# A change to a kernel

A Trainium2 kernel in raw Bass. Each change is traced through the code before it is run; then its result is given, and at the end why.

## The inputs

From the reference program:

~~~python
kernel_name = 'mk_dlrm_tower_d1_rec_r8_48d76f'
~~~

The reference program's inputs, by name, type and shape:

~~~text
dense_ctx: float32 [1024, 16]
ids: int32 [1024, 40]
tbl_0: float32 [1250, 64]
tbl_1: float32 [1250, 64]
tbl_2: float32 [1250, 64]
tbl_3: float32 [1000, 64]
tbl_4: float32 [125000, 64]
tbl_5: float32 [125000, 64]
tbl_6: float32 [1250, 64]
tbl_7: float32 [125000, 64]
tbl_8: float32 [1250, 64]
tbl_9: float32 [12500, 64]
tbl_10: float32 [12500, 64]
tbl_11: float32 [1250, 64]
tbl_12: float32 [12500, 64]
tbl_13: float32 [1000, 64]
tbl_14: float32 [12500, 64]
tbl_15: float32 [12500, 64]
tbl_16: float32 [12500, 64]
tbl_17: float32 [1000, 64]
tbl_18: float32 [12500, 64]
tbl_19: float32 [1000, 64]
tbl_20: float32 [1250, 64]
tbl_21: float32 [1000, 64]
tbl_22: float32 [1250, 64]
tbl_23: float32 [1250, 64]
tbl_24: float32 [1250, 64]
tbl_25: float32 [1250, 64]
tbl_26: float32 [1250, 64]
tbl_27: float32 [1000, 64]
tbl_28: float32 [1250, 64]
tbl_29: float32 [1250, 64]
tbl_30: float32 [1000, 64]
tbl_31: float32 [1250, 64]
tbl_32: float32 [1250, 64]
tbl_33: float32 [1250, 64]
tbl_34: float32 [1000, 64]
tbl_35: float32 [1250, 64]
tbl_36: float32 [1250, 64]
tbl_37: float32 [1000, 64]
tbl_38: float32 [1000, 64]
tbl_39: float32 [1000, 64]
W_top1: float32 [796, 512]
b_top1: float32 [512]
W_top2: float32 [512, 256]
b_top2: float32 [256]
W_top3: float32 [256, 1]
L0_rec_kernel: float32 [64, 780, 64]
~~~

## The kernel

This version passes the check below.

~~~python
from contextlib import ExitStack
import numpy as np
import concourse.bass as bass
from concourse import mybir
P = 128
FIELDS, EMBED, BATCH = 40, 64, 1024
DENSE, HID1, HID2 = 16, 512, 256
BLOCKS = FIELDS // 2
HALF = 512
HALVES = BATCH // HALF
BTILES = BATCH // P
QUAD = 4
GROUP = 16 * QUAD
CHUNK = 4
STEP_COLS = 2 * P
RAW_RING, X_RING, Y_RING = 4, 2, 8
R_RING, HL_RING = 3, 2
def pair_index(i, j):
    return i * (2 * FIELDS - i - 1) // 2 + (j - i - 1)
def plan():
    steps, tiles = [], []
    for n in range(BLOCKS):
        if n % 2:
            steps.append(("diag", n, n, len(tiles)))
            tiles.append([(2 * n - 2, 2 * n - 1), (2 * n, 2 * n + 1)])
        for m in range(n):
            steps.append(("full", n, m, len(tiles)))
            tiles.append([(2 * m, 2 * n), (2 * m + 1, 2 * n)])
            tiles.append([(2 * m, 2 * n + 1), (2 * m + 1, 2 * n + 1)])
    return steps, tiles
STEPS, TILES = plan()
NSTEPS, NTILES = len(STEPS), len(TILES)
CHUNKS = NSTEPS // CHUNK
QUADS = -(-NTILES // QUAD)
GROUPS = -(-NTILES // GROUP)
DENSE_ROW = P - DENSE
SEL = 32 - 2
assert NSTEPS % CHUNK == 0
def z_row(q):
    return q // GROUP, 32 * (q % QUAD) + 2 * ((q % GROUP) // QUAD)
def turn_steps():
    first = [next((s for s, x in enumerate(STEPS) if x[1] == n), 0) for n in range(BLOCKS)]
    out = [0, 0]
    for n in range(2, BLOCKS):
        ahead = 0 if n <= 6 else 2
        out.append(first[n] - ahead)
    return out
TURN = turn_steps()
def build(nc, dense_t, ids, tables, w1, b1, w2, b2, w3, kstream, consts, out):
    F32, F32R, I32 = mybir.dt.float32, mybir.dt.float32r, mybir.dt.int32
    ALU, ACT = mybir.AluOpType, mybir.ActivationFunctionType
    with ExitStack() as ctx:
        def sb(name, shape, dt=F32):
            return ctx.enter_context(nc.sbuf_tensor(name, shape, dt))
        def sem(name):
            return ctx.enter_context(nc.semaphore(name))
        cst = sb("cst", [P, P + SEL + 32])
        ident = cst[:, 0:P]
        sel = cst[:, P:P + SEL + 32]
        idx = sb("idx", [P, BTILES, FIELDS], I32)
        raw = sb("raw", [P, RAW_RING, BTILES, P])
        emb = sb("emb", [P, BLOCKS, BATCH])
        diag_emb = sb("diag_emb", [P, BATCH])
        x = sb("x", [P, X_RING, 2, BATCH], F32R)
        k_raw = sb("k_raw", [P, R_RING, CHUNK, STEP_COLS])
        k_hi = sb("k_hi", [P, HL_RING, CHUNK, STEP_COLS], F32R)
        k_lo = sb("k_lo", [P, HL_RING, CHUNK, STEP_COLS], F32R)
        y = sb("y", [P, Y_RING, BATCH])
        z = sb("z", [P, GROUPS, BATCH])
        w3_sb = sb("w3_sb", [P, HID2 // P])
        b1_sb = sb("b1_sb", [P, HID1 // P])
        b2_sb = sb("b2_sb", [P, HID2 // P])
        out_sb = y[0:1, 0, :]
        w1_sb = raw[:, :, :, :].rearrange("p r t c -> p (r t c)")[:, 0:GROUPS * HID1].rearrange(
            "p (g n) -> p g n", g=GROUPS)
        w2_sb = emb[:, BLOCKS - 1, :].rearrange("p (k n) -> p k n", n=HID2)
        h1 = emb[:, 0:HID1 // P, :]
        h2 = emb[:, HID1 // P:HID1 // P + HID2 // P, :]
        prod = [ctx.enter_context(nc.psum_tensor(f"prod{i}", [P, BATCH], F32)) for i in range(2)]
        zsum = ctx.enter_context(nc.psum_tensor("zsum", [P, BATCH], F32))
        turned = ctx.enter_context(nc.psum_tensor("turned", [P, BATCH], F32))
        idx_in = sem("idx_in")
        const_in = sem("const_in")
        small_in = sem("small_in")
        w1_in = sem("w1_in")
        w2_in = sem("w2_in")
        gathered = [sem(f"gathered{i}") for i in range(RAW_RING)]
        k_in = [sem(f"k_in{i}") for i in range(R_RING)]
        khi_ready = sem("khi_ready")
        klo_ready = sem("klo_ready")
        block_turned = sem("block_turned")
        emb_ready = sem("emb_ready")
        block_saved = sem("block_saved")
        xhi_ready = sem("xhi_ready")
        xlo_ready = sem("xlo_ready")
        prod_ready = sem("prod_ready")
        y_ready = sem("y_ready")
        quad_summed = sem("quad_summed")
        z_saved = sem("z_saved")
        h_acc = sem("h_acc")
        h_ready = sem("h_ready")
        out_done = sem("out_done")
        def steps_tiles(s):
            return STEPS[s][3] if s < NSTEPS else NTILES
        def tiles_before_block(n):
            return next((STEPS[s][3] for s in range(NSTEPS) if STEPS[s][1] >= n), NTILES)
        block = ctx.enter_context(nc.Block())
        @block.sync
        def _(sp):
            sp.dma_start(idx[:, :, :], ids.rearrange("(t p) f -> p t f", p=P)).then_inc(idx_in, 16)
            sp.dma_start(cst[:, :], consts).then_inc(const_in, 16)
            for c in range(CHUNKS):
                if c >= R_RING:
                    sp.wait_ge(klo_ready, c - R_RING + 1)
                for h in range(2):
                    sp.dma_start(k_raw[64 * h:64 * h + 64, c % R_RING, :, :],
                                 kstream[:, c, :, :]).then_inc(k_in[c % R_RING], 16)
                if c == 2:
                    sp.dma_start(z[DENSE_ROW:P, GROUPS - 1, :], dense_t).then_inc(small_in, 16)
                    sp.dma_start(w3_sb[:, :], w3).then_inc(small_in, 16)
                    sp.dma_start(b1_sb[:, :], b1).then_inc(small_in, 16)
                    sp.dma_start(b2_sb[:, :], b2).then_inc(small_in, 16)
            sp.wait_ge(block_turned, BLOCKS)
            sp.dma_start(w1_sb, w1).then_inc(w1_in, 16)
            sp.wait_ge(xlo_ready, 2 * BLOCKS)
            sp.dma_start(w2_sb, w2).then_inc(w2_in, 16)
            sp.wait_ge(h_ready, 2 * (HID1 // P + HID2 // P) + HALVES)
            sp.dma_start(out, out_sb).then_inc(out_done, 16)
            sp.wait_ge(out_done, 16)
        @block.gpsimd
        def _(pool):
            pool.wait_ge(idx_in, 16)
            for n in range(BLOCKS):
                if n >= RAW_RING:
                    pool.wait_ge(block_turned, n - RAW_RING + 1)
                for t in range(BTILES):
                    for f in range(2):
                        pool.indirect_dma_start(
                            raw[:, n % RAW_RING, t, EMBED * f:EMBED * (f + 1)], None, tables[2 * n + f],
                            bass.IndirectOffsetOnAxis(ap=idx[:, t, 2 * n + f:2 * n + f + 1], axis=0),
                        ).then_inc(gathered[n % RAW_RING], 16)
        @block.tensor
        def _(pe):
            pe.wait_ge(const_in, 16)
            def turn(n):
                pe.wait_ge(gathered[n % RAW_RING], 16 * 2 * BTILES * (n // RAW_RING + 1))
                if n:
                    pe.wait_ge(block_saved, n)
                for t in range(BTILES):
                    last = pe.transpose(turned[:, P * t:P * (t + 1)], raw[:, n % RAW_RING, t, :], ident)
                last.then_inc(block_turned, 1)
            def product(q, passes):
                if q >= 2:
                    pe.wait_ge(y_ready, q - 1)
                acc = prod[q % 2]
                for i, (w, mov) in enumerate(passes):
                    for h in range(HALVES):
                        last = pe.matmul(acc[:, HALF * h:HALF * (h + 1)], w, mov[:, HALF * h:HALF * (h + 1)],
                                         start=(i == 0), stop=(i == len(passes) - 1))
                last.then_inc(prod_ready, 1)
            def reduce_quad(k):
                tiles = range(QUAD * k, min(QUAD * (k + 1), NTILES))
                g, slot = QUAD * k // GROUP, (QUAD * k % GROUP) // QUAD
                if slot == 0 and g:
                    pe.wait_ge(z_saved, g)
                pe.wait_ge(y_ready, tiles[-1] + 1)
                for h in range(HALVES):
                    for q in tiles:
                        c = 32 * (q % QUAD)
                        last = pe.matmul(zsum[c:c + 32, HALF * h:HALF * (h + 1)],
                                         sel[:, SEL - 2 * slot:SEL - 2 * slot + 32],
                                         y[:, q % Y_RING, HALF * h:HALF * (h + 1)],
                                         start=(slot == 0), stop=(q + QUAD >= min(NTILES, GROUP * (g + 1))),
                                         tile_position=(0, c))
                last.then_inc(quad_summed, 1)
            turn(0)
            turn(1)
            quads = 0
            for s, (kind, n, m, q) in enumerate(STEPS):
                for nn in range(2, BLOCKS):
                    if TURN[nn] == s:
                        turn(nn)
                c = s // CHUNK
                if s % CHUNK == 0:
                    pe.wait_ge(klo_ready, c + 1)
                if s == 0 or STEPS[s - 1][1] != n:
                    pe.wait_ge(xlo_ready, 2 * n + 2)
                hi, lo = (k[:, c % HL_RING, s % CHUNK, :] for k in (k_hi, k_lo))
                if kind == "full":
                    for f in range(2):
                        cols = slice(P * f, P * (f + 1))
                        mov = x[:, n % X_RING, f, :]
                        product(q + f, [(hi[:, cols], mov), (lo[:, cols], mov)])
                else:
                    passes = []
                    for f in range(2):
                        cols = slice(P * f, P * (f + 1))
                        mov = x[:, (n - 1 + f) % X_RING, 1, :]
                        passes += [(hi[:, cols], mov), (lo[:, cols], mov)]
                    product(q, passes)
                done = steps_tiles(s + 1)
                while QUAD * (quads + 1) <= done - 2:
                    reduce_quad(quads)
                    quads += 1
            while quads < QUADS:
                reduce_quad(quads)
                quads += 1
            pe.wait_ge(small_in, 16 * 4)
            pe.wait_ge(w1_in, 16)
            pe.wait_ge(w2_in, 16)
            banks = [prod[0][:, 0:HALF], prod[0][:, HALF:], prod[1][:, 0:HALF], prod[1][:, HALF:]]
            accs = 0
            def layer(w, src, rows, h, k_tiles, out_rows, need):
                nonlocal accs
                pe.wait_ge(*need)
                if accs >= 4:
                    pe.wait_ge(h_ready, accs - 3)
                for k in range(k_tiles):
                    last = pe.matmul(banks[accs % 4][0:out_rows, :], w[:, k, rows],
                                     src[:, k, HALF * h:HALF * (h + 1)], start=(k == 0), stop=(k == k_tiles - 1))
                last.then_inc(h_acc, 1)
                accs += 1
            for h in range(HALVES):
                for m in range(HID1 // P):
                    layer(w1_sb, z, slice(P * m, P * (m + 1)), h, GROUPS, P, (z_saved, GROUPS))
            for h in range(HALVES):
                for m in range(HID2 // P):
                    layer(w2_sb, h1, slice(P * m, P * (m + 1)), h, HID1 // P, P, (h_ready, HID1 // P * (h + 1)))
            w3_v = w3_sb[:, :].rearrange("p (k o) -> p k o", o=1)
            for h in range(HALVES):
                layer(w3_v, h2, slice(0, 1), h, HID2 // P, 1, (h_ready, 2 * HID1 // P + HID2 // P * (h + 1)))
        @block.scalar
        def _(act):
            def split_k(c):
                act.wait_ge(k_in[c % R_RING], 32 * (c // R_RING + 1))
                if c >= HL_RING:
                    act.wait_ge(prod_ready, steps_tiles(CHUNK * (c - HL_RING + 1)))
                act.copy(k_hi[:, c % HL_RING, :, :], k_raw[:, c % R_RING, :, :]).then_inc(khi_ready, 1)
            def save_block(n):
                act.wait_ge(block_turned, n + 1)
                if n >= X_RING:
                    act.wait_ge(prod_ready, tiles_before_block(n - 1) + (n % 2 == 0))
                act.copy(emb[:, n, :], turned[:, :]).then_inc(emb_ready, 1)
                for f in range(2):
                    rows = slice(64 * f, 64 * f + 64)
                    act.copy(x[rows, n % X_RING, f, :], turned[rows, :]).then_inc(xhi_ready, 1)
                r = slice(64 * (n % 2), 64 * (n % 2) + 64)
                if n >= 2 and n % 2 == 0:
                    act.wait_ge(y_ready, tiles_before_block(n - 1) + 1)
                act.copy(diag_emb[r, :], turned[0:64, :]).then_inc(block_saved, 1)
            def save_z(g):
                act.wait_ge(quad_summed, min(GROUP // QUAD * (g + 1), QUADS))
                rows = P if g < GROUPS - 1 else DENSE_ROW
                act.copy(z[0:rows, g, :], zsum[0:rows, :]).then_inc(z_saved, 1)
            split_k(0)
            split_k(1)
            save_block(0)
            save_block(1)
            groups = 0
            for s in range(NSTEPS):
                if s % CHUNK == 2 and s // CHUNK + 1 >= 2 and s // CHUNK + 1 < CHUNKS:
                    split_k(s // CHUNK + 1)
                for nn in range(2, BLOCKS):
                    if TURN[nn] == s:
                        save_block(nn)
                while groups < GROUPS - 1 and GROUP * (groups + 1) <= steps_tiles(s + 1) - 4:
                    save_z(groups)
                    groups += 1
            while groups < GROUPS:
                save_z(groups)
                groups += 1
            banks = [prod[0][:, 0:HALF], prod[0][:, HALF:], prod[1][:, 0:HALF], prod[1][:, HALF:]]
            accs = 0
            for dst, bias, mtiles in ((h1, b1_sb, HID1 // P), (h2, b2_sb, HID2 // P)):
                for h in range(HALVES):
                    for m in range(mtiles):
                        act.wait_ge(h_acc, accs + 1)
                        act.activation(dst[:, m, HALF * h:HALF * (h + 1)], banks[accs % 4], ACT.Relu,
                                       bias=bias[:, m:m + 1]).then_inc(h_ready, 1)
                        accs += 1
            for h in range(HALVES):
                act.wait_ge(h_acc, accs + 1)
                act.copy(out_sb[:, HALF * h:HALF * (h + 1)], banks[accs % 4][0:1, :]).then_inc(h_ready, 1)
                accs += 1
        @block.vector
        def _(dve):
            def split_k(c):
                dve.wait_ge(khi_ready, c + 1)
                dve.tensor_tensor(k_lo[:, c % HL_RING, :, :], k_raw[:, c % R_RING, :, :],
                                  k_hi[:, c % HL_RING, :, :].bitcast(F32), ALU.subtract).then_inc(klo_ready, 1)
            def save_block(n):
                for f in range(2):
                    a, b = slice(64 * f, 64 * f + 64), slice(64 - 64 * f, 128 - 64 * f)
                    dve.wait_ge(emb_ready, n + 1)
                    dve.wait_ge(xhi_ready, 2 * n + f + 1)
                    dve.tensor_tensor(x[b, n % X_RING, f, :], emb[a, n, :], x[a, n % X_RING, f, :].bitcast(F32),
                                      ALU.subtract).then_inc(xlo_ready, 1)
            def multiply(q, e):
                dve.wait_ge(prod_ready, q + 1)
                if q >= Y_RING:
                    dve.wait_ge(quad_summed, (q - Y_RING) // QUAD + 1)
                dve.tensor_tensor(y[:, q % Y_RING, :], prod[q % 2][:, :], e, ALU.mult).then_inc(y_ready, 1)
            split_k(0)
            split_k(1)
            save_block(0)
            save_block(1)
            for s, (kind, n, m, q) in enumerate(STEPS):
                if s % CHUNK == 2 and s // CHUNK + 1 >= 2 and s // CHUNK + 1 < CHUNKS:
                    split_k(s // CHUNK + 1)
                for nn in range(2, BLOCKS):
                    if TURN[nn] == s:
                        save_block(nn)
                if kind == "full":
                    dve.wait_ge(emb_ready, m + 1)
                    for f in range(2):
                        multiply(q + f, emb[:, m, :])
                else:
                    dve.wait_ge(block_saved, n + 1)
                    multiply(q, diag_emb[:, :])
def kernel(**inputs):
    import concourse.bacc as bacc
    from concourse.bass_utils import run_bass_kernel_spmd
    a = {k: np.asarray(v) for k, v in inputs.items()}
    K = a["L0_rec_kernel"]
    kstream = np.zeros((EMBED, NSTEPS, 2, 2, EMBED), K.dtype)
    for s, (kind, n, m, q) in enumerate(STEPS):
        if kind == "full":
            for f in range(2):
                for r in range(2):
                    kstream[:, s, f, r] = K[:, pair_index(*TILES[q + f][r])]
        else:
            for f in range(2):
                kstream[:, s, f, f] = K[:, pair_index(*TILES[q][f])]
    kstream = kstream.reshape(EMBED, CHUNKS, CHUNK, STEP_COLS)
    W1 = a["W_top1"]
    w1 = np.zeros((P, GROUPS, HID1), W1.dtype)
    for q, pairs in enumerate(TILES):
        g, row = z_row(q)
        for r in range(2):
            w1[row + r, g] = W1[pair_index(*pairs[r])]
    w1[DENSE_ROW:, GROUPS - 1] = W1[-DENSE:]
    consts = np.zeros((P, P + SEL + 32), np.float32)
    consts[:, 0:P] = np.eye(P, dtype=np.float32)
    for r in range(2):
        consts[64 * r:64 * r + 64, P + SEL + r] = 1.0
    def chunks(w, n):
        return np.ascontiguousarray(w.reshape(n, P, -1).transpose(1, 0, 2))
    arrays = {
        "dense_t": np.ascontiguousarray(a["dense_ctx"].T),
        "ids": a["ids"],
        "w1": w1,
        "b1": np.ascontiguousarray(a["b_top1"].reshape(-1, P).T),
        "w2": chunks(a["W_top2"], HID1 // P),
        "b2": np.ascontiguousarray(a["b_top2"].reshape(-1, P).T),
        "w3": np.ascontiguousarray(a["W_top3"].reshape(-1, P).T),
        "kstream": kstream,
        "consts": consts,
    }
    for f in range(FIELDS):
        arrays[f"tbl_{f}"] = a[f"tbl_{f}"]
    nc = bacc.Bacc("TRN2", target_bir_lowering=False, num_devices=1)
    h = {k: nc.dram_tensor(k, v.shape, mybir.dt.from_np(v.dtype), kind="ExternalInput").ap()
         for k, v in arrays.items()}
    out = nc.dram_tensor("out", (BATCH, 1), mybir.dt.float32, kind="ExternalOutput").ap()
    build(nc, h["dense_t"], h["ids"], [h[f"tbl_{f}"] for f in range(FIELDS)], h["w1"], h["b1"], h["w2"],
          h["b2"], h["w3"], h["kstream"], h["consts"], out.rearrange("b o -> o b"))
    got = run_bass_kernel_spmd(nc, [arrays], core_ids=[0])
    return got.results[0]["out"]
~~~

## The check

Each version is built for the chip and then run in the instruction-level simulator with its race detector on. The run must end, and the outputs must be finite and agree with the reference within bounds. A version can fail by a data race, a semaphore race, a deadlock, NaN or inf, wrong values, a read of memory that it has not written, or a refusal by the build. The simulator fills memory that was never written with NaN and refuses most reads of bytes that still belong to an earlier tile. The race detector takes semaphore waits and drains, with what follows from them, as order. Queue order serves between TensorE's matmuls and transposes, except in the row-tile case below; on another engine it does not order a compute instruction's write after an earlier compute instruction's read, whatever the distance. It also counts as data races, when nothing orders them, two engines on one PSUM bank and 32-partition quadrant, reads included; two matmuls from different row tiles of one tiling mode into one bank and quadrant; and two Pool instructions in which different Q7 cores both read or both write the same 16 partitions, the cores being counted from each operand's start partition. A wait on an engine's compute instruction covers its earlier compute instructions. Most reads of SBUF or PSUM bytes last written under another tensor's name are refused, padding included.

## Change 1, to the kernel above

~~~diff
--- before.py
+++ after.py
@@ -38,14 +38,33 @@
 assert NSTEPS % CHUNK == 0
 def z_row(q):
     return q // GROUP, 32 * (q % QUAD) + 2 * ((q % GROUP) // QUAD)
+def sum_place(i):
+    return QUAD * (i // HALVES) + QUAD + 1 + 2 * (i % HALVES)
+AHEAD = 4
+X_POOL = 8
 def turn_steps():
     first = [next((s for s, x in enumerate(STEPS) if x[1] == n), 0) for n in range(BLOCKS)]
     out = [0, 0]
     for n in range(2, BLOCKS):
-        ahead = 0 if n <= 6 else 2
+        ahead = 0 if n <= 6 else 2 if n < X_POOL else AHEAD
         out.append(first[n] - ahead)
     return out
 TURN = turn_steps()
+K_POOL = 8
+X_POOL = 8
+CALM = 36
+PER_STEP = 2
+def gather_plan():
+    out = [[] for _ in range(NSTEPS)]
+    units = [(n, t, f) for n in range(RAW_RING, BLOCKS) for t in range(BTILES) for f in range(2)]
+    for s in range(NSTEPS):
+        while units and TURN[units[0][0] - RAW_RING] <= s and (s < CALM or len(out[s]) < PER_STEP):
+            out[s].append(units.pop(0))
+    assert not units
+    for s, us in enumerate(out):
+        assert all(s < TURN[n] or s < CALM for n, _, _ in us)
+    return out
+GATHERS = gather_plan()
 def build(nc, dense_t, ids, tables, w1, b1, w2, b2, w3, kstream, consts, out):
     F32, F32R, I32 = mybir.dt.float32, mybir.dt.float32r, mybir.dt.int32
     ALU, ACT = mybir.AluOpType, mybir.ActivationFunctionType
@@ -95,7 +114,7 @@
         xlo_ready = sem("xlo_ready")
         prod_ready = sem("prod_ready")
         y_ready = sem("y_ready")
-        quad_summed = sem("quad_summed")
+        half_summed = sem("half_summed")
         z_saved = sem("z_saved")
         h_acc = sem("h_acc")
         h_ready = sem("h_ready")
@@ -127,18 +146,40 @@
             sp.wait_ge(h_ready, 2 * (HID1 // P + HID2 // P) + HALVES)
             sp.dma_start(out, out_sb).then_inc(out_done, 16)
             sp.wait_ge(out_done, 16)
+        def split_weights(eng, c):
+            eng.wait_ge(khi_ready, c + 1)
+            eng.tensor_tensor(k_lo[:, c % HL_RING, :, :], k_raw[:, c % R_RING, :, :],
+                              k_hi[:, c % HL_RING, :, :].bitcast(F32), ALU.subtract).then_inc(klo_ready, 1)
+        def split_block(eng, n):
+            eng.wait_ge(emb_ready, n + 1)
+            for f in range(2):
+                a, b = slice(64 * f, 64 * f + 64), slice(64 - 64 * f, 128 - 64 * f)
+                eng.wait_ge(xhi_ready, 2 * n + f + 1)
+                eng.tensor_tensor(x[b, n % X_RING, f, :], emb[a, n, :], x[a, n % X_RING, f, :].bitcast(F32),
+                                  ALU.subtract).then_inc(xlo_ready, 1)
         @block.gpsimd
         def _(pool):
+            def gather(n, t, f):
+                pool.indirect_dma_start(
+                    raw[:, n % RAW_RING, t, EMBED * f:EMBED * (f + 1)], None, tables[2 * n + f],
+                    bass.IndirectOffsetOnAxis(ap=idx[:, t, 2 * n + f:2 * n + f + 1], axis=0),
+                ).then_inc(gathered[n % RAW_RING], 16)
             pool.wait_ge(idx_in, 16)
-            for n in range(BLOCKS):
-                if n >= RAW_RING:
-                    pool.wait_ge(block_turned, n - RAW_RING + 1)
+            for n in range(RAW_RING):
                 for t in range(BTILES):
                     for f in range(2):
-                        pool.indirect_dma_start(
-                            raw[:, n % RAW_RING, t, EMBED * f:EMBED * (f + 1)], None, tables[2 * n + f],
-                            bass.IndirectOffsetOnAxis(ap=idx[:, t, 2 * n + f:2 * n + f + 1], axis=0),
-                        ).then_inc(gathered[n % RAW_RING], 16)
+                        gather(n, t, f)
+            for s in range(NSTEPS):
+                c = s // CHUNK + 1
+                if s % CHUNK == 2 and max(2, K_POOL) <= c < CHUNKS:
+                    split_weights(pool, c)
+                for nn in range(max(2, X_POOL), BLOCKS):
+                    if TURN[nn] == s:
+                        split_block(pool, nn)
+                for n, t, f in GATHERS[s]:
+                    if (t, f) == (0, 0):
+                        pool.wait_ge(block_turned, n - RAW_RING + 1)
+                    gather(n, t, f)
         @block.tensor
         def _(pe):
             pe.wait_ge(const_in, 16)
@@ -158,24 +199,28 @@
                         last = pe.matmul(acc[:, HALF * h:HALF * (h + 1)], w, mov[:, HALF * h:HALF * (h + 1)],
                                          start=(i == 0), stop=(i == len(passes) - 1))
                 last.then_inc(prod_ready, 1)
-            def reduce_quad(k):
+            def reduce_quad(k, h):
                 tiles = range(QUAD * k, min(QUAD * (k + 1), NTILES))
                 g, slot = QUAD * k // GROUP, (QUAD * k % GROUP) // QUAD
                 if slot == 0 and g:
-                    pe.wait_ge(z_saved, g)
+                    pe.wait_ge(z_saved, HALVES * (g - 1) + h + 1)
                 pe.wait_ge(y_ready, tiles[-1] + 1)
-                for h in range(HALVES):
-                    for q in tiles:
-                        c = 32 * (q % QUAD)
-                        last = pe.matmul(zsum[c:c + 32, HALF * h:HALF * (h + 1)],
-                                         sel[:, SEL - 2 * slot:SEL - 2 * slot + 32],
-                                         y[:, q % Y_RING, HALF * h:HALF * (h + 1)],
-                                         start=(slot == 0), stop=(q + QUAD >= min(NTILES, GROUP * (g + 1))),
-                                         tile_position=(0, c))
-                last.then_inc(quad_summed, 1)
+                for q in tiles:
+                    c = 32 * (q % QUAD)
+                    last = pe.matmul(zsum[c:c + 32, HALF * h:HALF * (h + 1)],
+                                     sel[:, SEL - 2 * slot:SEL - 2 * slot + 32],
+                                     y[:, q % Y_RING, HALF * h:HALF * (h + 1)],
+                                     start=(slot == 0), stop=(q + QUAD >= min(NTILES, GROUP * (g + 1))),
+                                     tile_position=(0, c))
+                last.then_inc(half_summed, 1)
+            def reduce_due(q, sums):
+                while sum_place(sums) == q:
+                    reduce_quad(sums // HALVES, sums % HALVES)
+                    sums += 1
+                return sums
             turn(0)
             turn(1)
-            quads = 0
+            sums = 0
             for s, (kind, n, m, q) in enumerate(STEPS):
                 for nn in range(2, BLOCKS):
                     if TURN[nn] == s:
@@ -191,6 +236,7 @@
                         cols = slice(P * f, P * (f + 1))
                         mov = x[:, n % X_RING, f, :]
                         product(q + f, [(hi[:, cols], mov), (lo[:, cols], mov)])
+                        sums = reduce_due(q + f, sums)
                 else:
                     passes = []
                     for f in range(2):
@@ -198,13 +244,10 @@
                         mov = x[:, (n - 1 + f) % X_RING, 1, :]
                         passes += [(hi[:, cols], mov), (lo[:, cols], mov)]
                     product(q, passes)
-                done = steps_tiles(s + 1)
-                while QUAD * (quads + 1) <= done - 2:
-                    reduce_quad(quads)
-                    quads += 1
-            while quads < QUADS:
-                reduce_quad(quads)
-                quads += 1
+                    sums = reduce_due(q, sums)
+            while sums < HALVES * QUADS:
+                reduce_quad(sums // HALVES, sums % HALVES)
+                sums += 1
             pe.wait_ge(small_in, 16 * 4)
             pe.wait_ge(w1_in, 16)
             pe.wait_ge(w2_in, 16)
@@ -222,7 +265,7 @@
                 accs += 1
             for h in range(HALVES):
                 for m in range(HID1 // P):
-                    layer(w1_sb, z, slice(P * m, P * (m + 1)), h, GROUPS, P, (z_saved, GROUPS))
+                    layer(w1_sb, z, slice(P * m, P * (m + 1)), h, GROUPS, P, (z_saved, HALVES * (GROUPS - 1) + h + 1))
             for h in range(HALVES):
                 for m in range(HID2 // P):
                     layer(w2_sb, h1, slice(P * m, P * (m + 1)), h, HID1 // P, P, (h_ready, HID1 // P * (h + 1)))
@@ -248,10 +291,13 @@
                 if n >= 2 and n % 2 == 0:
                     act.wait_ge(y_ready, tiles_before_block(n - 1) + 1)
                 act.copy(diag_emb[r, :], turned[0:64, :]).then_inc(block_saved, 1)
-            def save_z(g):
-                act.wait_ge(quad_summed, min(GROUP // QUAD * (g + 1), QUADS))
+            def last_sum(i):
+                return HALVES * (min(GROUP // QUAD * (i // HALVES + 1), QUADS) - 1) + i % HALVES
+            def save_z(i):
+                g, h = i // HALVES, slice(HALF * (i % HALVES), HALF * (i % HALVES + 1))
+                act.wait_ge(half_summed, last_sum(i) + 1)
                 rows = P if g < GROUPS - 1 else DENSE_ROW
-                act.copy(z[0:rows, g, :], zsum[0:rows, :]).then_inc(z_saved, 1)
+                act.copy(z[0:rows, g, h], zsum[0:rows, h]).then_inc(z_saved, 1)
             split_k(0)
             split_k(1)
             save_block(0)
@@ -263,10 +309,10 @@
                 for nn in range(2, BLOCKS):
                     if TURN[nn] == s:
                         save_block(nn)
-                while groups < GROUPS - 1 and GROUP * (groups + 1) <= steps_tiles(s + 1) - 4:
+                while groups < HALVES * GROUPS and sum_place(last_sum(groups)) < steps_tiles(s + 1):
                     save_z(groups)
                     groups += 1
-            while groups < GROUPS:
+            while groups < HALVES * GROUPS:
                 save_z(groups)
                 groups += 1
             banks = [prod[0][:, 0:HALF], prod[0][:, HALF:], prod[1][:, 0:HALF], prod[1][:, HALF:]]
@@ -284,32 +330,22 @@
                 accs += 1
         @block.vector
         def _(dve):
-            def split_k(c):
-                dve.wait_ge(khi_ready, c + 1)
-                dve.tensor_tensor(k_lo[:, c % HL_RING, :, :], k_raw[:, c % R_RING, :, :],
-                                  k_hi[:, c % HL_RING, :, :].bitcast(F32), ALU.subtract).then_inc(klo_ready, 1)
-            def save_block(n):
-                for f in range(2):
-                    a, b = slice(64 * f, 64 * f + 64), slice(64 - 64 * f, 128 - 64 * f)
-                    dve.wait_ge(emb_ready, n + 1)
-                    dve.wait_ge(xhi_ready, 2 * n + f + 1)
-                    dve.tensor_tensor(x[b, n % X_RING, f, :], emb[a, n, :], x[a, n % X_RING, f, :].bitcast(F32),
-                                      ALU.subtract).then_inc(xlo_ready, 1)
             def multiply(q, e):
                 dve.wait_ge(prod_ready, q + 1)
                 if q >= Y_RING:
-                    dve.wait_ge(quad_summed, (q - Y_RING) // QUAD + 1)
+                    dve.wait_ge(half_summed, HALVES * ((q - Y_RING) // QUAD + 1))
                 dve.tensor_tensor(y[:, q % Y_RING, :], prod[q % 2][:, :], e, ALU.mult).then_inc(y_ready, 1)
-            split_k(0)
-            split_k(1)
-            save_block(0)
-            save_block(1)
+            split_weights(dve, 0)
+            split_weights(dve, 1)
+            split_block(dve, 0)
+            split_block(dve, 1)
             for s, (kind, n, m, q) in enumerate(STEPS):
-                if s % CHUNK == 2 and s // CHUNK + 1 >= 2 and s // CHUNK + 1 < CHUNKS:
-                    split_k(s // CHUNK + 1)
-                for nn in range(2, BLOCKS):
+                c = s // CHUNK + 1
+                if s % CHUNK == 2 and 2 <= c < min(K_POOL, CHUNKS):
+                    split_weights(dve, c)
+                for nn in range(2, min(X_POOL, BLOCKS)):
                     if TURN[nn] == s:
-                        save_block(nn)
+                        split_block(dve, nn)
                 if kind == "full":
                     dve.wait_ge(emb_ready, m + 1)
                     for f in range(2):
~~~

### Trace

1. The hunks, in order.
- Module level: adds `sum_place`, `AHEAD = 4`, `X_POOL = 8`, `K_POOL = 8`, `GATHERS`; `TURN[n]` moves earlier for n ≥ 8.
- `quad_summed` becomes `half_summed`.
- New `split_weights` (`k_raw`, `k_hi`, `k_lo`, `klo_ready`) and `split_block` (`emb`, `x`, `xlo_ready`), each taking an engine. Pool runs them for c ≥ 8 and n ≥ 8, between paced gathers into `raw`.
- PE: `reduce_quad(k, h)` handles one half of `zsum`, with a new `z_saved` count, placed by `reduce_due`.
- Layer 1 waits on `z_saved` per half.
- ACT: `save_z` copies one half, with a new emission rule.
- DVE: waits on `half_summed`; keeps the splits for c < 8 and n < 8.

2. Numbers. Block n has n + n%2 steps. First steps for n = 2..19: 2, 4, 8, 12, 18, 24, 32, 40, 50, 60, 72, 84, 98, 112, 128, 144, 162, 180. NSTEPS = 200, CHUNKS = 50, NTILES = 390, QUADS = 98, GROUPS = 7. `TURN[2..7]` = 2, 4, 8, 12, 18, 22; `TURN[8..19]` = 28, 36, 46, 56, 68, 80, 94, 108, 124, 140, 158, 176. `X_POOL = 8` stands above the call `TURN = turn_steps()`, so the name resolves.

3. Do the asserts of `gather_plan` hold? Blocks 4 and 5 go at s=0, block 6 at 2, and so on to block 12 at 28. From `CALM = 36`, two per step: block 13 in steps 36–43, block 14 in 46–53 (`TURN[14]` = 94), block 19 in 108–115 (`TURN[19]` = 176). The list empties and each gather precedes its turn. Reuse of a `raw` slot keeps `pool.wait_ge(block_turned, n - RAW_RING + 1)` before unit (0, 0).

4. Does the earlier turn overwrite a live `x` slot? `save_block(8)` at s=28 waits `prod_ready` ≥ `tiles_before_block(7) + 1` = 46. Slot 0 was last read by the diagonal product, tile 45. Pool's write of `x[b, ...]` follows `xhi_ready`, which follows that wait. Steps 28–31 read slot 1. Closed by the ACT wait; for n=19, s=176 lies inside block 18 (162–179) likewise.

5. Half sums. `sum_place` gives 5, 7, 9, 11, … Quad 0 half 0 follows product 5 and waits `y_ready` ≥ 4. `multiply(8)` overwrites `y` slot 0 after `half_summed` ≥ 2, issued after product 7; product 10 is the first to need multiply 8, so no cycle. Middle: multiply(200) waits 2·(48+1) = 98, sum 97 at place 199. Last in-loop sum is k=96, h=0 at place 389; sums 193–195 run in the tail loop.

6. `zsum` banks. The tensor is [128, 1024] fp32, one 2 KiB bank per half. `save_z(0)` waits `half_summed` ≥ 31 (`last_sum` 30, place 65) and reads bank 0, while PE may write bank 1 at place 67. The next write to bank 0 is k=16 at place 69, behind `z_saved` ≥ 1; bank 1 at place 71 behind `z_saved` ≥ 2. ACT emits the copy at the end of the step holding tile 65, so the PE work it awaits needs only earlier ACT work. Group 6: `last_sum` 194 and 195, waits 195 and 196, total increments 196. Layer 1 waits 13 and 14 of 14. `start=(slot == 0)` clears bits only in the bank of its own half. All counts agree.

7. `klo_ready` and `xlo_ready` now have two incrementers. Can Pool's first increment overtake DVE's last?
- `klo_ready`: DVE does c=7 at s=26. Pool c=8 waits `khi_ready` ≥ 9; ACT's `split_k(8)` waits `prod_ready` ≥ `steps_tiles(28)` = 52. Product 51 waited `y_ready` ≥ 50, which is multiply 49 of step 26, issued after DVE's split. A wait on an engine's compute instruction covers its earlier compute instructions, so the chain orders them.
- `xlo_ready`: Pool n=8 follows `prod_ready` ≥ 46, and product 45 followed `pe.wait_ge(xlo_ready, 16)`.
No semaphore race at either handover.

8. Deadlock on Pool? At s=46 Pool issues `split_weights(12)`, then `split_block(10)`; ACT issues `split_k(12)`, then `save_block(10)`, the same order. PE's `turn(10)` needs block 10's gathers from s=18. Each Pool wait at step s points at PE or ACT work of step ≤ s that depends on earlier Pool work only. Final counts: `xlo_ready` 40, `klo_ready` 50.

9. Operand legality on Pool. `emb`, `x`, `k_raw`, `k_hi`, `k_lo` are all SBUF, so the ban on PSUM is not touched. Both inputs of `split_block` start at `a`. The output starts at `b`, 64 partitions away, and has dtype F32R. Whether the build accepts either on Pool the Trainium skill does not say; the point stays open as a possible refusal, and nothing printed establishes it.

10. Q7 cores, counted from each operand's start partition as the check states.
- `split_block` f=0: core 0 reads partitions 0–15 and writes 64–79.
- `split_block` f=1: core 0 reads 64–79 and writes 0–15.
- `split_weights`, operands `[:, ...]` from partition 0: core 4 reads and writes 64–79.
The two halves of `split_block` share neither read nor written partitions. But f=1 and `split_weights` both read 64–79 with cores 0 and 4, and f=0 and `split_weights` both write 64–79 with cores 0 and 4. The Trainium skill, page GPSIMD Engine Reference, says consecutive Pool instructions are no barrier between the cores; by the check's rule these pairs need a wait or an explicit drain. Is there one?

11. First pair: `split_block(pool, 8)` at s=28, then block 12's gathers, then `split_weights(pool, 8)` at s=30. The waits between them:
- `block_turned` ≥ 9: PE's `turn(8)`, which precedes the split.
- `khi_ready` ≥ 9: ACT's copy, behind `k_in[2]` (SP waited `klo_ready` ≥ 6) and `prod_ready` ≥ 52 (steps up to 27).
The first wait on `xlo_ready` ≥ 18 is PE's at step 32, after both. Pool itself never waits on `xlo_ready` or `klo_ready`. Nothing orders the pair.

12. It recurs. At s=46 `split_block(10)` directly follows `split_weights(12)`; its waits lead back to `turn(10)`, and PE has by then seen only `klo_ready` ≥ 12, which is chunk 11. The tensors differ (`emb`, `x` against `k_*`), but the check words this rule by partitions and cores, not by bytes. On DVE these splits were outside that rule.

13. Weighing. Counts, banks, handovers and deadlock close (steps 3–8). A refusal of the Pool operands would come earlier but is not shown by any printed line. The unordered Pool pair of step 11 exists on every schedule and is met at step 30. The forecast is a data race between `split_block(pool, 8)` and `split_weights(pool, 8)` on partitions 64–79; a pass remains possible only if the rule applies to shared bytes alone.

Verdict before the run: it fails with a data race (chance of passing: 22 in 100).

### Result

The version failed with a data race.

~~~text
RaceCondition: Serialization hazard (Pool instruction with Q7 core 4 reading SBUF partitions 64-79 then Pool instruction with Q7 core 0 reading SBUF partitions 64-79): the earlier instruction completes at semaphore $107 >= 768 and engine Pool has only waited for $107 >= 512 when the current instruction issues; two Q7 cores both reading, or both writing, the same 16 SBUF partitions at the same time can corrupt data and hang the Pool engine (seen on trn2 hardware). Make the Pool engine wait for the earlier instruction's completion before it issues the current one.
Earlier instruction:
I-749 :  PL DMACopy out=[dt.float32@raw_set+3008:[[4096, 128], [1, 64]]] in=[dt.float32@tbl_21_set:[[64, 1000], [1, 64]], dt.int32@idx_set+301:[[320, 128], [1, 1]], R[Pool_last_index_747]] queue=qPoolDynamic mode=Copy oob_is_err=True cce_op=AluOpType.bypass single_packet=False ant_dge_precooked=False  update:S[gathered2]+=16
Current instruction:
I-803 :  PL TensorTensor wait:S[xhi_ready]>=18 out=[dt.float32r@x_set+1024:[[4096, 64], [1, 1024]]] in=[dt.float32@emb_set+1318912:[[20480, 64], [1, 1024]], dt.float32@x_set+263168:[[4096, 64], [1, 1024]]] op=AluOpType.subtract  update:S[xlo_ready]++1
~~~

## Trying a fix

The earlier instruction is the last gather of block 10: `tbl_21` is field 2·10+1, and `idx_set+301` is t=7, field 21. It completes `gathered2` at 768, after blocks 2, 6 and 10; Pool knows only 512. It reads `idx` from partition 0, so core 4 takes 64–79. The current one is `split_block(pool, 8)`, f=1, whose inputs start at 64, so core 0 reads 64–79. The line `split_block(pool, nn)` brought the two together. Step 11 found only the like pair with `split_weights`, which clashes in reads and in writes. Pool must wait for all issued gathers and for `split_weights` before a block split, and for that split before anything starting at partition 0. Waits around these calls keep the splits on Pool; the operands cannot share one start, since the low part crosses halves.

~~~diff
--- before.py
+++ after.py
@@ -160,5 +160,7 @@
         @block.gpsimd
         def _(pool):
+            issued = [0] * RAW_RING
             def gather(n, t, f):
+                issued[n % RAW_RING] += 1
                 pool.indirect_dma_start(
                     raw[:, n % RAW_RING, t, EMBED * f:EMBED * (f + 1)], None, tables[2 * n + f],
@@ -174,7 +176,11 @@
                 if s % CHUNK == 2 and max(2, K_POOL) <= c < CHUNKS:
                     split_weights(pool, c)
+                    pool.wait_ge(klo_ready, c + 1)
                 for nn in range(max(2, X_POOL), BLOCKS):
                     if TURN[nn] == s:
+                        for i in range(RAW_RING):
+                            pool.wait_ge(gathered[i], 16 * issued[i])
                         split_block(pool, nn)
+                        pool.wait_ge(xlo_ready, 2 * nn + 2)
                 for n, t, f in GATHERS[s]:
                     if (t, f) == (0, 0):
~~~

Every gather and `split_weights` is complete before a Pool block split, and both its halves before the next Pool work. The halves share no read or written partitions with each other. Each count includes everything issued so far, and later increments follow the wait, so no semaphore race appears. The new waits need only work already issued by Pool or ordered before it, so no deadlock follows. A fault later in the run, hidden by this one, remains the main risk. Chance of passing: 87 in 100.

The patched version passed the check.

The run confirms that waits around the Pool splits close the race and that with them in the check reports no further fault; it does not prove each wait alone, and the patched version was not run on a chip. This cures the fault and keeps the splits on Pool. Some order is spare: gathers now wait behind `split_weights` though both start at partition 0, so that overlap is given up, and `split_block`'s f=0 waits although only f=1 clashes with a gather. Of f=1 only the inputs start at partition 64; its output starts at partition 0.

## Why change 1 failed

The check states the rule: two Pool instructions in which different Q7 cores both read, or both write, the same 16 partitions need a wait or an explicit drain between them. In the original kernel Pool issued only gathers, all starting at partition 0, so each partition group kept one core, and the block splits ran on DVE. The message reports corruption and a Pool hang on trn2 from this hazard, so a chip is exposed too (not run).

The trace in hindsight. The rule and the offending instruction were right, but the reported partner was missed. Step 10 decided it: `split_block` f=1 has core 0 reading 64–79. It compared only the two splits and left out the gathers, which the message counts as Pool instructions.

Step 11 names block 12's gathers in passing, but its "First pair" is not the first reported: that is `gather(10, 7, 1)` with `split_block(pool, 8)`. Step 13 is right that its own pair is met at step 30, but its forecast of that pair is wrong: the reported race comes earlier, at step 28.

The result settles step 9, since the build accepted the Pool operands of `split_block`, and the doubt of step 13, since the reported pair shares no tensor.

To carry over. When an instruction moves onto Pool, count the Q7 cores of its reads and of its writes from each operand's start partition. Compare reads with reads and writes with writes, against every earlier Pool instruction whose completion Pool has not waited for, indirect gathers included, and against every later one that Pool issues before it has waited for the moved instruction.
